# A change to a kernel

A Trainium2 kernel in raw Bass. Each change is traced through the code before it is run; then its result is given, and at the end why.

## The inputs

The reference program's inputs, by name, type and shape:

~~~text
x: float32 [4, 512, 128]
ctx_1024: float32 [4, 154, 128]
mask_BxS2_ff1: float32 [4, 154]
mask_Bx1xSxS2_ff0: float32 [4, 1, 512, 154]
L0_xattn_wq: float32 [128, 128]
L0_xattn_wk: float32 [128, 128]
L0_xattn_wv: float32 [128, 128]
L0_xattn_wo: float32 [128, 128]
L0_xattn_bo: float32 [128]
L0_xattn_ln_gamma: float32 [128]
L0_xattn_ln_beta: float32 [128]
L1_xattn_sa_wq: float32 [128, 128]
L1_xattn_sa_bq: float32 [128]
L1_xattn_sa_wk: float32 [128, 128]
L1_xattn_sa_bk: float32 [128]
L1_xattn_sa_wv: float32 [128, 128]
L1_xattn_sa_bv: float32 [128]
L1_xattn_sa_wo: float32 [128, 128]
L1_xattn_sa_bo: float32 [128]
L1_xattn_ca_wq: float32 [128, 128]
L1_xattn_ca_bq: float32 [128]
L1_xattn_ca_wk: float32 [128, 128]
L1_xattn_ca_bk: float32 [128]
L1_xattn_ca_wv: float32 [128, 128]
L1_xattn_ca_bv: float32 [128]
L1_xattn_ca_wo: float32 [128, 128]
L1_xattn_ca_bo: float32 [128]
L1_xattn_ln1_g: float32 [128]
L1_xattn_ln1_b: float32 [128]
L1_xattn_ln2_g: float32 [128]
L1_xattn_ln2_b: float32 [128]
L1_xattn_ln3_g: float32 [128]
L1_xattn_ln3_b: float32 [128]
L1_xattn_router_w: float32 [128, 8]
L1_xattn_router_b: float32 [8]
L1_xattn_e_w1: float32 [8, 128, 512]
L1_xattn_e_b1: float32 [8, 512]
L1_xattn_e_w2: float32 [8, 512, 128]
L1_xattn_e_b2: float32 [8, 128]
L2_xattn_ln1_g: float32 [128]
L2_xattn_ln1_b: float32 [128]
L2_xattn_ln2_g: float32 [128]
L2_xattn_ln2_b: float32 [128]
L2_xattn_ln3_g: float32 [128]
L2_xattn_ln3_b: float32 [128]
L2_xattn_a1_wq: float32 [128, 128]
L2_xattn_a1_wk: float32 [128, 128]
L2_xattn_a1_wv: float32 [128, 128]
L2_xattn_a1_wo: float32 [128, 128]
L2_xattn_a1_bo: float32 [128]
L2_xattn_a2_wq: float32 [128, 128]
L2_xattn_a2_wk: float32 [128, 128]
L2_xattn_a2_wv: float32 [128, 128]
L2_xattn_a2_wo: float32 [128, 128]
L2_xattn_a2_bo: float32 [128]
L2_xattn_ff_w1: float32 [128, 1024]
L2_xattn_ff_b1: float32 [1024]
L2_xattn_ff_w2: float32 [512, 128]
L2_xattn_ff_b2: float32 [128]
L2_xattn_d_q1: float32 [1]
L2_xattn_d_k1: float32 [1]
L2_xattn_d_v1: float32 [1]
L2_xattn_d_w1: float32 [1]
L2_xattn_d_q2: float32 [1]
L2_xattn_d_k2: float32 [1]
L2_xattn_d_v2: float32 [1]
L2_xattn_d_w2: float32 [1]
L3_xattn_ln1_w: float32 [128]
L3_xattn_ln2_w: float32 [128]
L3_xattn_Wq: float32 [128, 1024]
L3_xattn_Wk: float32 [128, 256]
L3_xattn_Wv: float32 [128, 256]
L3_xattn_Wo: float32 [1024, 128]
L3_xattn_Wgate: float32 [128, 512]
L3_xattn_Wup: float32 [128, 512]
L3_xattn_Wdown: float32 [512, 128]
~~~

## The kernel

This version passes the check below. Parts that the changes do not touch are left out, as marked.

~~~python
import concourse.bass as bass
import numpy as np
from concourse import mybir
from contextlib import ExitStack
B, TOKENS, CTX, D = 4, 512, 154, 128
P = 128
HEADS, HD = 16, 8
TILES = TOKENS // P
CTX_TAIL = CTX - P
GQ_HEADS, KV_HEADS, GQ_HD = 16, 4, 64
EXPERTS, FF = 8, 512
CH = FF // P
ROUND = 1.5 * 2.0 ** 23
HALF_ROUND = 1024.0
LOWEST = -1.0e30
STEPS = HEADS * 2
# ... lines 17 to 22 stand in the diff
        "L2_xattn_ln3_g", "L2_xattn_ln3_b", "L3_xattn_ln1_w", "L3_xattn_ln2_w"]
ROWS = ["L1_xattn_sa_bv", "L1_xattn_ca_bv",
        "L0_xattn_bo", "L1_xattn_sa_bo", "L1_xattn_ca_bo", "L2_xattn_a1_bo", "L2_xattn_a2_bo", "L2_xattn_ff_b2",
# ... lines 26 to 31 left out
class Attention:
    def __init__(self, index, name, cross, bias=False, masked=False, quant=0, causal=False, grouped=False):
        self.index, self.name, self.cross, self.bias, self.masked = index, name, cross, bias, masked
        self.quant, self.causal, self.grouped = quant, causal, grouped
        self.hT = (1, 2, 3, 5, 6, 8)[index]
        self.quant_base = (index - 3) * STEPS
        self.exact = index < 3
# ... lines 39 to 44 stand in the diff
        self.per_group = len(self.steps) // GROUPS
    def keys(self, p):
        return CTX if self.cross else (2 * P * (p + 1) if self.causal else TOKENS)
    def key_tiles(self, p):
# ... lines 49 to 56 stand in the diff
            if self.cross:
                out.append((g, [[(j, 0, 0, 0)] for j in range(4)] + [[(None, 1, 0, 0)]]))
# ... lines 59 to 66 left out
ATTNS = [Attention(0, "L0", cross=True, masked=True),
# ... lines 68 to 73 left out
UNITS = {i: [(g, b, pieces) for b, (g, units) in enumerate(z) for pieces in units] for i, z in BATCHES.items()}
UNIT_BASE, BATCH_BASE = {}, {}
units_so_far = batches_so_far = steps_so_far = 0
for a in ATTNS:
    a.base = steps_so_far
    steps_so_far += len(a.steps)
    if a.exact:
# ... lines 81 to 83 left out
KEY_BANKS = [(0, 1, 2), (3, 4, 5), (6, 7)]
ALL_STACKS = [len(KEY_BANKS) + PAIRS if a.cross else 2 * PAIRS for a in ATTNS[:3]]
STACK_BASE = [sum(ALL_STACKS[:i]) for i in range(3)]
# ... lines 87 to 97 stand in the diff
    return number, copied
CHUNK, COPIED = count_chunks()
# ... lines 100 to 105 left out
def build(nc, io, out):
    fp32, bf16, fp16, u32 = mybir.dt.float32, mybir.dt.bfloat16, mybir.dt.float16, mybir.dt.uint32
    ALU, ACT, AX = mybir.AluOpType, mybir.ActivationFunctionType, mybir.AxisListType
    ctx = ExitStack()
    with ctx:
        def sb(name, shape, dt=fp32):
            return ctx.enter_context(nc.sbuf_tensor(name, shape, dt))
        def sem(name):
            return ctx.enter_context(nc.semaphore(name))
        ident = sb("ident", [P, P])
        ident_half = sb("ident_half", [P, P], fp16)
# ... lines 117 to 125 left out
        sizes = sb("sizes", [P, 8])
        inv_sizes = sb("inv_sizes", [P, 8])
        exp_scale = sb("exp_scale", [P, 2])
        out_scale = sb("out_scale", [P, 2])
# ... lines 130 to 170 left out
        gq_qT = sb("gq_qT", [P, GQ_HEADS // 2, TOKENS])
        gq_o = sb("gq_o", [P, TILES, GQ_HEADS * GQ_HD])
        place = gq_qT[:, :, :].rearrange("p a b -> p (a b)").bitcast(bf16)
# ... lines 174 to 184 left out
        gq_v = sb("gq_v", [P, 2, KV_HEADS * GQ_HD])
        top_rows = gq_v[:, :, :].rearrange("p a b -> p (a b)").bitcast(bf16).rearrange("p (a q) -> p a q", a=2)
# ... lines 187 to 189 left out
        pad_rows = sb("pad_rows", [P, CTX], bf16)
        pad_terms = sb("pad_terms", [P, 3, CTX], bf16)
# ... lines 192 to 197 stand in the diff
        vf = sb("vf", [P, TILES, D])
        o = sb("o", [P, TILES, D])
        acc_sb = [z[:, :, :].rearrange("p a b -> p (a b)") for z in (vf, o)]
        pad_col = sb("pad_col", [P, 2])
        pad_col_add = sb("pad_col_add", [P, 2])
        codes = sb("codes", [P, 2, 2, TOKENS], fp16)
        place = codes[:, :, :, :].rearrange("p a b q -> p (a b q)").bitcast(fp32)
        shifted = place[:, 0:4 * CTX].rearrange("p (a b k) -> p a b k", a=2, b=2)
        turn = place.rearrange("p (a q) -> p a q", a=2)
# ... lines 207 to 216 stand in the diff
        total = sb("total", [P, TILES * HEADS])
        inv_total = sb("inv_total", [P, TILES * HEADS])
        oT = sb("oT", [P, TOKENS])
        gq_oT = gq_qT
        gq_kT = sb("gq_kT", [P, 2, KV_HEADS, CTX])
        ff_h = gq_qT[:, :, :].rearrange("p (a c) q -> p a c q", a=2)
# ... lines 223 to 233 left out
        score = [ctx.enter_context(nc.psum_tensor(f"score{i}", [P, 2, 512], fp32)) for i in range(2)]
        trans = [ctx.enter_context(nc.psum_tensor(f"trans{i}", [P, 512], fp32)) for i in range(2)]
        acc = ctx.enter_context(nc.psum_tensor("acc", [P, 512], fp32))
        misc = ctx.enter_context(nc.psum_tensor("misc", [P, 512], fp32))
# ... lines 238 to 268 left out
        q_ready = sem("q_ready")
        k_ready = sem("k_ready")
# ... lines 271 to 273 left out
        probs_ready = sem("probs_ready")
        inv_ready = sem("inv_ready")
        top_found = sem("top_found")
        codes_ready = sem("codes_ready")
        chunk_raised = sem("chunk_raised")
# ... lines 279 to 285 stand in the diff
        summed = sem("summed")
        parts_ready = sem("parts_ready")
# ... lines 288 to 305 left out
        gq_q_ready = sem("gq_q_ready")
# ... lines 307 to 337 left out
        def load_sequence(sp, one, arrived):
            col_dram = io["mask_BxS2_ff1"][one, :].rearrange("a k -> k a")
            for dst, src in [(x[:, :, :], x_dram[one, :, :, :].rearrange("a p t d -> p (a t) d")),
# ... lines 341 to 347 left out
                sp.dma_start(dst, src).then_inc(arrived, 16)
        with nc.Block() as once:
# ... lines 350 to 364 left out
            def _(act):
                act.wait_ge(weights_in, 16 * len(loads))
                for dst, src in late_loads:
                    act.dma_start(whole(dst), src).then_inc(late_weights_in, 16)
# ... lines 369 to 379 left out
            def _(sp):
                for dst, src in loads:
                    sp.dma_start(dst if isinstance(dst, bass.AP) else whole(dst), src).then_inc(weights_in, 16)
# ... lines 383 to 386 left out
            def _(pool):
# ... lines 388 to 390 left out
                nc.gpsimd.memset(gq_kT[:, :, :, :], 0.0)
                nc.gpsimd.memset(ctxT_tail4[:, :, :], 0.0)
# ... lines 393 to 398 stand in the diff
                nc.gpsimd.memset(v_cols[:, :, :, :], 0.0).then_inc(cleared, 1)
                nc.gpsimd.memset(v_tail[:, :, :], 0.0).then_inc(cleared, 1)
# ... lines 401 to 403 left out
                for i in range(2):
                    nc.gpsimd.memset(wide[:, :, i, :, 16 + HD * i:16 + HD * (i + 1)], 1.0)
            @once.vector
            def _(dve):
# ... lines 408 to 418 left out
                for j in range(4):
                    rows_j = slice(32 * j, 32 * j + CTX_TAIL)
                    for i in range(2):
                        at = i * (P + HD) + 32 * j + 16
# ... lines 423 to 439 left out
        def copy_chunk(copy, s, c, tiles):
            full = [k for k, m in tiles if m == P]
            if full:
                ins = copy(pT[:, s % 2, full[0]:full[-1] + 1, :],
                           trans[c % 2][:, 0:2 * P * len(full)].rearrange("p (k q) -> p k q", q=2 * P))
            if len(full) < len(tiles):
                at = 2 * P * len(full)
                ins = copy(pT[0:CTX_TAIL, s % 2, tiles[-1][0], :], trans[c % 2][0:CTX_TAIL, at:at + 2 * P])
            return ins
        with nc.Fori(0, B) as b:
          with nc.Block() as block:
# ... lines 451 to 460 left out
            def _(pe):
                def raise_tiles(src):
                    for t in range(TILES):
                        ins = nc.tensor.transpose(misc[:, t * P:(t + 1) * P], src[:, t, :], ident[:, :])
                    return ins
# ... lines 466 to 571 left out
                def scores(a, i):
                    p, h = a.steps[i]
                    if i >= 2:
                        pe.wait_ge(top_ready if a.masked else probs_ready,
                                   (a.base if a.masked else a.quant_base) + i - 1)
                    for j in range(2):
                        t = 2 * p + j
                        n = a.keys(p)
                        dst = one_bank(i, j) if a.grouped else score[i % 2][:, j, 0:n]
                        if a.grouped:
                            q, k = gq_qT[:, h // 2, :], gq_kT[:, h % 2, h // (GQ_HEADS // KV_HEADS), :]
                        else:
                            r = 32 * (h // 4)
                            q, k = qT_codes[r:r + 32, :], k4_codes[r:r + 32, h % 4, :]
                        ins = nc.tensor.matmul(dst, q[:, t * P:(t + 1) * P], k[:, 0:n], start=True, stop=True)
                    ins.then_inc(scores_ready, 1)
# ... lines 588 to 599 left out
                def scores_transposed(a, u):
# ... lines 601 to 604 left out
                    if u >= 2:
                        pe.wait_ge(expT_ready, at - 1)
# ... lines 607 to 629 left out
                def weigh_batch(a, b):
# ... lines 631 to 634 left out
                    if b == 0:
                        pe.wait_ge(v_spread, sum(6 if z.cross else 2 * TILES for z in ATTNS[:a.index + 1]))
# ... lines 637 to 640 left out
                    for n, ((j, k, q0, c0), src) in enumerate(sorted(pieces, key=lambda z: z[0][1])):
                        src = src[:, c0:c0 + TOKENS - q0]
                        if j is None:
                            at = g % 2 * P
# ... lines 645 to 657 left out
                def attend_exact(a):
                    own = not a.cross
# ... lines 660 to 673 left out
                    per = len(UNITS[a.index]) // GROUPS
                    b = 0
                    for g in range(GROUPS):
                        sent = 0
                        for n in range(per):
# ... lines 679 to 691 left out
                            if n == per - 2 and g + 1 < GROUPS:
                                raise_tops(a, g + 1)
                    pe.wait_ge(top_ready, a.base + len(a.steps))
                    raise_norm(a, 0)
                    while b < len(BATCHES[a.index]):
                        weigh_batch(a, b)
                        b += 1
# ... lines 699 to 708 stand in the diff
                            pe.wait_ge(chunk_copied[who], n)
# ... lines 710 to 747 stand in the diff
                                                  gq_o[:, 2 * p + j, c * P:(c + 1) * P], ident[:, :])
                    ins.then_inc(oT_raised, 1)
                    if k:
# ... lines 751 to 785 stand in the diff
                        ins = nc.tensor.matmul(acc_t[:, t, :], oT[:, t * P:(t + 1) * P], attn_w[a.index][:, 3, :],
                                               start=True, stop=True)
                    ins.then_inc(wo_ready, 1)
                def ups(w, c, bank):
                    return nc.tensor.matmul(bank, w[:, c * P:(c + 1) * P], hT[:, :], start=True, stop=True)
                def downs(bank, h, w):
# ... lines 792 to 796 left out
                def experts():
# ... lines 798 to 809 left out
                    def down(e):
# ... lines 811 to 813 left out
                        downs(trans[e % 2], ff_h[:, e % 2, :, :], e_w2[:, e, :, :]).then_inc(down_raised, 1)
                    up(0)
                    for e in range(EXPERTS):
# ... lines 817 to 830 left out
                        if e == 5:
                            pe.wait_ge(ctx_normed, 1)
                            raise_context(ctx_n, misc).then_inc(ctxT_raised, 1)
                        down(e)
                def feed_forward(n, w_g, w_u, w_d):
# ... lines 836 to 843 left out
                    downs(trans[0], ff_h[:, 0, :, :], w_d).then_inc(ff_down_raised, 1)
                def grouped_project_context():
                    pe.wait_ge(ctx_nT_ready, 1)
                    for g in range(KV_HEADS):
                        at = slice((g % 2) * CTX, (g % 2 + 1) * CTX)
# ... lines 849 to 857 left out
                def grouped_project():
                    pe.wait_ge(hT_ready, 8)
                    pe.wait_ge(k_ready, 3)
                    for c in range(GQ_HEADS // 2):
# ... lines 862 to 865 left out
                        at = slice(c * P, (c + 1) * P)
# ... lines 867 to 869 left out
                raise_context(ctx_in, trans[0]).then_inc(ctxT_raised, 1)
                raise_tiles(x).then_inc(normedT_raised, 1)
                pe.wait_ge(ctxT_ready, 1)
                for a in ATTNS[:3]:
# ... lines 874 to 876 left out
                    attend_exact(a)
# ... lines 878 to 880 left out
                raise_normed(5)
                own, cross = ATTNS[3:5]
# ... lines 883 to 895 stand in the diff
                feed_forward(0, ff_w1[:, FF:], ff_w1[:, 0:FF], ff_w2)
                grouped_project_context()
                raise_normed(8)
                grouped_project()
                attend(ATTNS[5])
                grouped_wo(GQ_HEADS - 1)
# ... lines 902 to 905 left out
            def _(act):
# ... lines 907 to 932 left out
                def copy_key_bank(a, n):
                    act.wait_ge(select_raised, STACK_BASE[a.index] + n + 1)
                    of, pairs = KEY_BANKS[n], len(KEY_BANKS[n])
                    src = up_bank[n][:, 0:pairs * CTX].rearrange("p (c k) -> p c k", k=CTX)
# ... lines 937 to 945 left out
                def copy_stack(a, n):
                    c = n // 2
                    act.wait_ge(select_raised, STACK_BASE[a.index] + n + 1)
                    bank = up_bank[n] if n < 4 else trans[n % 2] if n < 8 else misc
# ... lines 950 to 956 left out
                def attend_exact(a):
                    units = UNITS[a.index]
                    per = len(units) // GROUPS
                    half = len(BATCHES[a.index]) // 2
                    def copy_acc(x):
                        act.wait_ge(weighed, BATCH_BASE[a.index] + half * (x + 1))
                        nc.scalar.copy(acc_sb[x], acc[:, :]).then_inc(acc_copied, 1)
# ... lines 964 to 968 left out
                    for u, (g, b, pieces) in enumerate(units):
# ... lines 970 to 977 left out
                        nc.scalar.activation(expT[u % SLOTS], trans[u % 2][:, :], ACT.Exp, bias=bias)\
# ... lines 979 to 982 left out
                            copy_query_stack(a, 4 + 2 * g + n)
                        if g + 1 < GROUPS and n == per - 2:
# ... lines 985 to 991 stand in the diff
                            act.wait_ge(top_ready, a.base + i + 1)
                            if i >= 2:
                                if a.quant:
                                    act.wait_ge(codes_ready, a.quant_base + i - 1)
                                else:
                                    act.wait_ge(chunk_raised, CHUNK[a.index, i - 2][-1] + 1)
                            for j in range(2):
                                at = (2 * p + j) * HEADS + h
                                src = shifted[:, i % 2, j, :] if a.masked else score[i % 2][:, j, 0:n]
                                ins = nc.scalar.activation(
                                    probs[:, i % 2, j, 0:n], src, ACT.Exp, bias=minus_top[:, at:at + 1],
# ... lines 1003 to 1009 stand in the diff
                                who, _ = COPIED[c]
# ... lines 1011 to 1021 stand in the diff
                    act.wait_ge(shifted_logits, 1)
                    nc.scalar.activation(route[:, :, :], logits[:, :, :], ACT.Exp).then_inc(route_exp, 1)
                    act.wait_ge(gap_ready, 1)
                    nc.scalar.activation(r2[:, :], r1[:, :], ACT.Exp).then_inc(gap_exp, 1)
                    for e in range(EXPERTS):
# ... lines 1027 to 1033 left out
                        if e == 3:
                            act.wait_ge(combineT_raised, 1)
                            nc.scalar.copy(combineT[:, :], misc[0:EXPERTS, :]).then_inc(combineT_ready, 1)
                        if e == 6:
                            act.wait_ge(ctxT_raised, 2)
                            nc.scalar.activation(ctx_nT[:, :], misc[:, 0:CTX], ACT.Copy, scale=col("L3_xattn_ln1_w"))\
                                .then_inc(ctx_nT_ready, 1)
                def gates(n, func):
                    for c in range(CH):
                        act.wait_ge(gate_raised, n * CH + c + 1)
                        if c >= 2:
                            act.wait_ge(ff_h_ready, n * CH + c - 1)
# ... lines 1046 to 1054 stand in the diff
                nc.scalar.copy(ctxT[:, :], trans[0][:, 0:CTX]).then_inc(ctxT_ready, 1)
                features(1)
                for a in ATTNS[:3]:
# ... lines 1058 to 1070 left out
                    attend_exact(a)
                    features(a.index + 2)
                up_experts()
# ... lines 1074 to 1080 stand in the diff
                nc.scalar.copy(gq_v[:, 0, :], trans[1][:, 0:KV_HEADS * GQ_HD])
                nc.scalar.copy(gq_v[0:CTX_TAIL, 1, :], trans[1][0:CTX_TAIL, KV_HEADS * GQ_HD:]).then_inc(v_ready, 1)
                features(8)
                attend(ATTNS[5])
# ... lines 1085 to 1087 left out
            def _(dve):
                order = [0]
                def then(ins):
                    order[0] += 1
                    ins.then_inc(dve_order, 1)
                    dve.wait_ge(dve_order, order[0])
# ... lines 1094 to 1117 left out
                def spread_values(a, dst, src, i, j=None):
                    r = slice(src.start_partition(), src.start_partition() + src.shape[0])
                    def heads(z):
                        z = z.rearrange("p (a i j d) -> p a i j d", a=2, i=2, j=4)
                        return z[:, :, i, :, :] if j is None else z[:, :, :, j, :]
# ... lines 1123 to 1128 left out
                def rounded(a, dst, src, size, m=P):
                    s = 4 * (a.quant - 1) + size
                    then(nc.vector.tensor_scalar(dst, src, inv_sizes[0:m, s:s + 1], ROUND,
                                                 ALU.mult, ALU.add))
                    then(nc.vector.tensor_scalar(dst, dst, ROUND - 128.0, ROUND + 127.0, ALU.max, ALU.min))
                def value_codes(a):
                    dve.wait_ge(v_raised, a.index + 1)
# ... lines 1136 to 1142 stand in the diff
                    if a.quant:
                        for side in ("kq" if a.cross else "qk"):
                            dve.wait_ge(k_raised if side == "k" else q_raised, a.index + 1)
                            if side == "q":
                                rounded(a, qT[:, :], misc[:, :], 0)
                                nc.vector.tensor_scalar(qT_codes[:, :], qT[:, :], -ROUND, None, ALU.add)\
                                    .then_inc(q_ready, 1)
                            else:
# ... lines 1151 to 1154 left out
                                ins.then_inc(k_ready, 1)
                        return
                    def split(side, n):
                        src, p3 = {"q": qT, "k": kf}[side], parts[side]
# ... lines 1159 to 1172 left out
                    for c in range(2):
                        n = STACK_BASE[a.index] + (len(KEY_BANKS) + c + 1 if a.cross else 2 * c + 2)
                        bank = (up_bank[3], trans[0])[c] if a.cross else up_bank[2 * c + 1]
                        dve.wait_ge(select_raised, n)
                        nc.vector.tensor_copy(q_stack[:, c, :], bank[:, :]).then_inc(stacked["dve"], 1)
# ... lines 1178 to 1188 left out
                def split_tops(a, g):
                    tops = minus_top[:, :].rearrange("p (t h) -> p t h", h=HEADS)[:, :, 4 * g:4 * g + 4]
                    to = top_cols[:, g % 2, :, :, :]
# ... lines 1192 to 1199 left out
                def attend_exact(a):
# ... lines 1201 to 1209 left out
                    for t in range(TILES + 1):
                        if t < TILES:
                            at = slice(t * P, (t + 1) * P)
                            nc.vector.reciprocal(inv_sum[:, at], score[0][:, 1, at]).then_inc(dve_order, 1)
                        if t:
                            at = slice((t - 1) * P, t * P)
# ... lines 1216 to 1218 left out
                def top_exact(a, i):
# ... lines 1220 to 1222 left out
                    if a.cross:
                        dst = tops[:, :, 2 * n:2 * n + 2]
                        src = score[i % 2][:, :, 0:2 * CTX].rearrange("p s (j k) -> p s j k", j=2)
                    else:
                        dst, src = tops[:, :, n], score[i % 2][:, :, 0:P * (n + 1)]
                    nc.vector.tensor_reduce(dst, src, axis=AX.X, op=ALU.max, negate=True).then_inc(top_ready, 1)
                def top(a, i):
                    p, h = a.steps[i]
                    n = a.keys(p)
                    two = slice(2 * p, 2 * p + 2)
                    dst = minus_top[:, :].rearrange("p (t h) -> p t h", h=HEADS)[:, two, h]
                    raw = top_score[:, :].rearrange("p (t h) -> p t h", h=HEADS)[:, two, h]
                    dve.wait_ge(scores_ready, a.base + i + 1)
                    if a.grouped:
                        if i >= 2:
                            dve.wait_ge(probs_ready, a.quant_base + i - 1)
                        for j in range(2):
                            t = 2 * p + j
                            ins = nc.vector.tensor_tensor_reduce(
                                out=shifted[:, i % 2, j, :], in0=one_bank(i, j), in1=mask_add[:, t, :], scale=1.0,
                                scalar=-3.0e38, op0=ALU.add, op1=ALU.max,
                                accum_out=top_score[:, t * HEADS + h:t * HEADS + h + 1])
                        then(ins)
                        nc.vector.tensor_scalar(dst, raw, -1.0, None, ALU.mult).then_inc(top_ready, 1)
                    else:
                        nc.vector.tensor_reduce(raw, score[i % 2][:, :, 0:n], axis=AX.X, op=ALU.max, negate=True)\
                            .then_inc(top_found, 1)
                def invert(a, i):
                    p, h = a.steps[i]
# ... lines 1252 to 1264 stand in the diff
                    for j in range(2):
                        at = (2 * p + j) * HEADS + h
# ... lines 1267 to 1280 stand in the diff
                            for c, tiles in zip(CHUNK[a.index, s], a.chunks(p)):
                                if COPIED[c][0] != "dve":
# ... lines 1283 to 1313 stand in the diff
                        dve.wait_ge(out_written, (b + 1) * 16)
                    dst = x if 4 <= n <= 7 else y
# ... lines 1316 to 1322 stand in the diff
                    then(add_up(a.index + 1, acc_t))
                    norm(a.index + 1, y)
                dve.wait_ge(logits_raised, 1)
                then(nc.vector.tensor_tensor(logits[:, :, :],
                                             misc[:, 0:TILES * EXPERTS].rearrange("p (t e) -> p t e", t=TILES),
                                             router_b[:, :].unsqueeze(1).to_broadcast([P, TILES, EXPERTS]), ALU.add))
# ... lines 1329 to 1363 left out
                nc.vector.tensor_scalar(spread[:, 0:2], spread[:, 0:2], 1e-6, None, ALU.add).then_inc(ctx_stats, 1)
# ... lines 1365 to 1385 left out
                nc.vector.tensor_tensor(x[:, :, :], x[:, :, :], row_all(POST_BIAS[3]), ALU.add).then_inc(x_ready, 1)
# ... lines 1387 to 1425 left out
                ins.then_inc(k_ready, 1)
                for c in range(GQ_HEADS // 2):
                    dve.wait_ge(gq_q_raised, c + 1)
                    if c >= 2:
                        dve.wait_ge(gq_q_ready, c - 1)
                    elif c == 0:
                        dve.wait_ge(k_ready, 3)
# ... lines 1433 to 1443 left out
            def _(pool):
                order = [0]
                def then(ins):
                    order[0] += 1
                    ins.then_inc(pool_order, 1)
                    pool.wait_ge(pool_order, order[0])
# ... lines 1450 to 1464 left out
                def quantise(a):
                    def heads(z, i):
                        p, h = a.steps[i]
                        return z[:, :].rearrange("p (t h) -> p t h", h=HEADS)[:, 2 * p:2 * p + 2, h]
                    def scale_top(i):
                        pool.wait_ge(top_found, a.quant_base + i + 1)
                        nc.gpsimd.tensor_scalar(heads(minus_top, i), heads(top_score, i),
                                                exp_scale[:, a.quant - 1:a.quant], None, ALU.mult).then_inc(top_ready, 1)
                    scale_top(0)
                    for i in range(STEPS):
                        p, h = a.steps[i]
# ... lines 1476 to 1487 stand in the diff
                                                          inv_total[:, at:at + 1], HALF_ROUND, ALU.mult, ALU.add)
                        ins.then_inc(codes_ready, 1)
                def pads():
                    nc.gpsimd.tensor_scalar(pad_col_add[:, :], pad_col[:, :], -1.0, 1.0e10, ALU.add, ALU.mult)
                    then(nc.gpsimd.tensor_scalar(pad_add[:, :], pad_rep[:, :], -1.0, 1.0e10, ALU.add, ALU.mult))
# ... lines 1493 to 1502 left out
                def tails(a):
                    pool.wait_ge(stacked["act"], ACT_STACK_BASE[a.index] + len(KEY_BANKS))
                    two = k_half_ctx[:, :, :].rearrange("p (g z s) k -> p g z s k", z=2, s=2)
                    for s in range(2):
                        r = slice(s * STACK, (s + 1) * STACK)
                        for z in range(2):
                            at = z * P + 64 * z + 32 * s
# ... lines 1510 to 1545 left out
                for c in range(GQ_HEADS // 2):
                    pool.wait_ge(gq_q_turned, c + 1)
                    nc.gpsimd.tensor_tensor(gq_qT[:, c, :], gq_qT[:, c, :], turn[:, c % 2, :], ALU.add)\
                        .then_inc(gq_q_ready, 1)
# ... lines 1550 to 1558 left out
def constants():
# ... lines 1560 to 1566 left out
    for n in range(2):
        for i in range(2):
            for j in range(4):
                for d in range(HD):
                    at = (4 * (2 * n + i) + j) * HD + d
# ... lines 1572 to 1600 left out
~~~

## The check

Each version is built for the chip and then run in the instruction-level simulator with its race detector on. The run must end, and the outputs must be finite and agree with the reference within bounds. A version can fail by a data race, a semaphore race, a deadlock, NaN or inf, wrong values, a read of memory that it has not written, or a refusal by the build. The simulator fills memory that was never written with NaN and refuses most reads of bytes that still belong to an earlier tile.

## Change 1, to the kernel above

~~~diff
--- before.py
+++ after.py
@@ -17,6 +17,8 @@
 GROUPS = HEADS // 4
 PAIRS = HEADS // 2
 SLOTS = 12
+CODE_SLOTS = 8
+QUADS = STEPS // 4
 COLS = ["L1_xattn_sa_bq", "L1_xattn_sa_bk", "L1_xattn_ca_bq", "L1_xattn_ca_bk",
         "L0_xattn_ln_gamma", "L0_xattn_ln_beta", "L1_xattn_ln1_g", "L1_xattn_ln1_b", "L1_xattn_ln2_g",
         "L1_xattn_ln2_b", "L2_xattn_ln1_g", "L2_xattn_ln1_b", "L2_xattn_ln2_g", "L2_xattn_ln2_b",
@@ -39,6 +41,8 @@
         self.lag = 3 if quant else 2
         if self.exact:
             self.steps = [(c, n) for c in range(PAIRS) for n in range(2 if cross else TILES)]
+        elif quant:
+            self.steps = [(p, 4 * j + i) for p in range(2) for i in range(4) for j in range(4)]
         else:
             self.steps = [(p, h) for p in range(2) for h in range(HEADS)]
         self.base = 0
@@ -49,8 +53,8 @@
         n = self.keys(p)
         return [(k, min(P, n - k * P)) for k in range((n + P - 1) // P)]
     def chunks(self, p):
-        t, per = self.key_tiles(p), (4 if self.quant else 2)
-        return [t[i:i + per] for i in range(0, len(t), per)]
+        t = self.key_tiles(p)
+        return [t[i:i + 2] for i in range(0, len(t), 2)]
     def batches(self):
         out = []
         for g in range(GROUPS):
@@ -87,11 +91,11 @@
 ACT_STACK_BASE = [sum(ALL_STACKS[:i]) - 2 * i for i in range(3)]
 def count_chunks():
     number, copied, n, by = {}, [], 0, {"act": 0, "dve": 0}
-    for a in ATTNS[3:]:
+    for a in ATTNS[5:]:
         for i, (p, _) in enumerate(a.steps):
             number[a.index, i] = list(range(n, n + len(a.chunks(p))))
             for _ in a.chunks(p):
-                who = "act" if n % 2 and not a.quant else "dve"
+                who = "act" if n % 2 else "dve"
                 by[who] += 1
                 copied.append((who, by[who]))
                 n += 1
@@ -192,6 +196,7 @@
         pad_left = sb("pad_left", [P, CTX])
         v_cols = sb("v_cols", [P, TILES, HEADS, 32])
         v_tail = sb("v_tail", [P, 2, 2 * (P + HD)])
+        v_quant = sb("v_quant", [P, TILES, HEADS, 32], bf16)
         ctxT_tail4 = sb("ctxT_tail4", [P, 4, 32])
         probs = sb("probs", [P, 2, 2, TOKENS])
         qT, kf = probs[:, 1, 0, :], probs[:, 1, 1, :]
@@ -207,10 +212,9 @@
         expT = [gq_o[:, n // 2, n % 2 * TOKENS:(n % 2 + 1) * TOKENS] for n in range(8)] +\
             [probs[:, 0, 0, :], probs[:, 0, 1, :], turn[:, 0, :], turn[:, 1, :]]
         pT = k4_codes[:, :, :].rearrange("p a b -> p (a b)").bitcast(fp32).rearrange("p (a b q) -> p a b q", a=2, b=2)
-        place = gq_o[:, 2:4, :].rearrange("p a b -> p (a b)").bitcast(bf16)
-        pT_codes = place[:, 0:4 * TOKENS].rearrange("p (a b q) -> p a b q", a=2, b=TILES)
-        qT_codes = place[:, 4 * TOKENS:5 * TOKENS]
-        v_codes = place[:, 5 * TOKENS:6 * TOKENS].rearrange("p (t d) -> p t d", d=D)
+        pT_codes = gq_o[:, :, :].rearrange("p a b -> p (a b)").bitcast(bf16)\
+            .rearrange("p (a b q) -> p a b q", a=CODE_SLOTS, b=TILES)
+        qT_codes = gq_qT[:, :, :].rearrange("p a b -> p (a b)").bitcast(bf16)[:, 0:TOKENS]
         ff_g = gq_o[:, 2, :].rearrange("p (a q) -> p a q", a=2)
         top_score = sb("top_score", [P, TILES * HEADS])
         minus_top = sb("minus_top", [P, TILES * HEADS])
@@ -279,7 +283,10 @@
         chunk_copied = {"act": sem("chunk_copied_act"), "dve": sem("chunk_copied_dve")}
         pv_ready = sem("pv_ready")
         o_step_ready = sem("o_step_ready")
-        o_ready = sem("o_ready")
+        codes_raised = sem("codes_raised")
+        codes_copied = sem("codes_copied")
+        quad_weighed = sem("quad_weighed")
+        oT_scaled = sem("oT_scaled")
         oT_raised = sem("oT_raised")
         oT_ready = sem("oT_ready")
         wo_ready = sem("wo_ready")
@@ -393,6 +400,7 @@
                 nc.gpsimd.memset(k_half[:, :, :].rearrange("p h k -> p (h k)").bitcast(fp32), 0.0)
                 nc.gpsimd.memset(k_half_ctx[:, :, :].rearrange("p h k -> p (h k)").bitcast(fp32), 0.0)
                 nc.gpsimd.memset(k_tail[:, :, :], 0.0)
+                nc.gpsimd.memset(v_quant[:, :, :, :], 0.0)
                 nc.gpsimd.memset(top_cols[:, :, :, :, :], 0.0)
                 nc.gpsimd.memset(pad_rows[:, :], 0.0)
                 nc.gpsimd.memset(ones_pad[:, :], 0.0)
@@ -699,10 +707,7 @@
                     raise_norm(a, 1)
                 def transposes(a, i):
                     p, h = a.steps[i]
-                    if a.quant:
-                        pe.wait_ge(codes_ready, a.quant_base + i + 1)
-                    else:
-                        pe.wait_ge(probs_ready, a.quant_base + i + 1)
+                    pe.wait_ge(probs_ready, a.quant_base + i + 1)
                     for c, tiles in zip(CHUNK[a.index, i], a.chunks(p)):
                         if c >= 2:
                             who, n = COPIED[c - 2]
@@ -710,38 +715,30 @@
                         for slot, (k, m) in enumerate(tiles):
                             for j in range(2):
                                 at = slice((2 * slot + j) * P, (2 * slot + j + 1) * P)
-                                if a.quant:
-                                    ins = nc.tensor.transpose(trans[c % 2][:, :].bitcast(fp16)[0:m, at],
-                                                              codes[:, i % 2, j, k * P:k * P + m], ident_half[:, :])
-                                else:
-                                    ins = nc.tensor.transpose(trans[c % 2][0:m, at],
-                                                              probs[:, i % 2, j, k * P:k * P + m], ident[:, :])
+                                ins = nc.tensor.transpose(trans[c % 2][0:m, at],
+                                                          probs[:, i % 2, j, k * P:k * P + m], ident[:, :])
                         ins.then_inc(chunk_raised, 1)
                 def weigh(a, i):
                     p, h = a.steps[i]
                     for c in CHUNK[a.index, i]:
                         who, n = COPIED[c]
                         pe.wait_ge(chunk_copied[who], n)
-                    if a.grouped and i >= 2:
+                    if i >= 2:
                         pe.wait_ge(o_step_ready, i - 1)
                     tiles = a.key_tiles(p)
                     for j in range(2):
                         for k, m in tiles:
-                            src = (pT_codes if a.quant else pT)[0:m, i % 2, k, j * P:(j + 1) * P]
-                            if a.grouped:
-                                g = h // (GQ_HEADS // KV_HEADS)
-                                dst = (misc if i % 2 else acc)[:, j * GQ_HD:(j + 1) * GQ_HD]
-                                vals = gq_v[0:m, k, g * GQ_HD:(g + 1) * GQ_HD]
-                            else:
-                                dst = acc[:, (2 * p + j) * D + h * HD:(2 * p + j) * D + (h + 1) * HD]
-                                vals = v_codes[0:m, k, h * HD:(h + 1) * HD]
+                            src = pT[0:m, i % 2, k, j * P:(j + 1) * P]
+                            g = h // (GQ_HEADS // KV_HEADS)
+                            dst = (misc if i % 2 else acc)[:, j * GQ_HD:(j + 1) * GQ_HD]
+                            vals = gq_v[0:m, k, g * GQ_HD:(g + 1) * GQ_HD]
                             ins = nc.tensor.matmul(dst, src, vals, start=(k == 0), stop=(k == tiles[-1][0]))
                     ins.then_inc(pv_ready, 1)
                 def grouped_out(s):
                     k = s // 2
                     pe.wait_ge(o_step_ready, s + 1)
                     if k:
-                        pe.wait_ge(oT_ready, 2 + k)
+                        pe.wait_ge(oT_ready, k)
                     p, c = k // 8, k % 8
                     for j in range(2):
                         ins = nc.tensor.transpose(out_bank[:, j * P:(j + 1) * P],
@@ -751,35 +748,63 @@
                         grouped_wo(k - 1)
                 def grouped_wo(k):
                     p, c = k // 8, k % 8
-                    pe.wait_ge(oT_ready, 2 + k + 1)
+                    pe.wait_ge(oT_ready, k + 1)
                     for j in range(2):
                         ins = nc.tensor.matmul(wo_bank[:, (2 * p + j) * D:(2 * p + j + 1) * D],
                                                gq_oT[:, c, (2 * p + j) * P:(2 * p + j + 1) * P], gq_wo[:, c, :],
                                                start=(k == 0 and j == 0), stop=(k == GQ_HEADS - 1 and j == 1))
                     if k == GQ_HEADS - 1:
                         ins.then_inc(wo_ready, 1)
-                def attend(a):
-                    if a.grouped:
-                        pe.wait_ge(gq_q_ready, GQ_HEADS // 2)
-                    else:
-                        pe.wait_ge(q_ready, a.index - 2)
+                def raise_codes(a, i):
+                    p, h = a.steps[i]
+                    n = a.quant_base + i
+                    pe.wait_ge(codes_ready, n + 1)
+                    if i >= 2:
+                        pe.wait_ge(codes_copied, n - 1)
+                    for k, m in a.key_tiles(p):
+                        for j in range(2):
+                            at = slice((2 * k + j) * P, (2 * k + j + 1) * P)
+                            ins = nc.tensor.transpose(trans[n % 2][:, :].bitcast(fp16)[0:m, at],
+                                                      codes[:, i % 2, j, k * P:k * P + m], ident_half[:, :])
+                    ins.then_inc(codes_raised, 1)
+                def weigh_quad(a, n):
+                    p, i = n // 4, n % 4
+                    pe.wait_ge(codes_copied, a.quant_base + 4 * n + 4)
+                    tiles = a.key_tiles(p)
+                    for k, m in tiles:
+                        for j in range(4):
+                            ins = nc.tensor.matmul(acc[32 * j:32 * j + 32, 2 * P * p:2 * P * (p + 1)],
+                                                   v_quant[0:m, k, 4 * j + i, :],
+                                                   pT_codes[0:m, (4 * n + j) % CODE_SLOTS, k, :],
+                                                   start=(i == 0 and k == 0), stop=(i == 3 and k == tiles[-1][0]))
+                    ins.then_inc(quad_weighed, 1)
+                def attend_quant(a):
+                    pe.wait_ge(q_ready, a.index - 2)
                     pe.wait_ge(k_ready, a.index - 2)
-                    for i in range(STEPS + a.lag + (4 if a.grouped else 1)):
+                    for i in range(STEPS + a.lag + 1):
                         if i < STEPS:
                             scores(a, i)
-                        if i == a.lag and a.quant:
+                        if i == a.lag:
                             pe.wait_ge(v_ready, a.index - 2)
+                        if 0 <= i - a.lag < STEPS:
+                            raise_codes(a, i - a.lag)
+                        if i > a.lag and (i - a.lag) % 4 == 0:
+                            weigh_quad(a, (i - a.lag) // 4 - 1)
+                def attend(a):
+                    pe.wait_ge(gq_q_ready, GQ_HEADS // 2)
+                    pe.wait_ge(k_ready, a.index - 2)
+                    for i in range(STEPS + a.lag + 4):
+                        if i < STEPS:
+                            scores(a, i)
                         if 0 <= i - a.lag < STEPS:
                             transposes(a, i - a.lag)
                         if a.lag < i <= STEPS + a.lag:
                             weigh(a, i - a.lag - 1)
-                        if a.grouped and i >= a.lag + 4 and (i - a.lag) % 2:
+                        if i >= a.lag + 4 and (i - a.lag) % 2:
                             grouped_out(i - a.lag - 4)
                 def project_out(a):
                     if not a.exact:
-                        pe.wait_ge(o_ready, a.index - 2)
-                        raise_tiles(o).then_inc(oT_raised, 1)
-                        pe.wait_ge(oT_ready, a.index - 2)
+                        pe.wait_ge(oT_scaled, a.index - 2)
                     for t in range(TILES):
                         if a.exact:
                             pe.wait_ge(oT_tile_ready, TILES * a.index + t + 1)
@@ -883,13 +908,13 @@
                 project_queries(own)
                 project_keys(own)
                 project_values(own)
-                attend(own)
+                attend_quant(own)
                 project_out(own)
                 project_keys(cross)
                 project_values(cross)
                 raise_normed(6)
                 project_queries(cross)
-                attend(cross)
+                attend_quant(cross)
                 project_out(cross)
                 raise_normed(7)
                 pe.wait_ge(hT_ready, 7)
@@ -985,7 +1010,7 @@
                             copy_tops(g + 1)
                     copy_acc(1)
                 def attend(a):
-                    for i in range(STEPS + a.lag + (4 if a.grouped else 0)):
+                    for i in range(STEPS + a.lag + 4 if a.grouped else STEPS):
                         if i < STEPS:
                             p, h = a.steps[i]
                             n = a.keys(p)
@@ -1003,7 +1028,7 @@
                                     scale=exp_scale[:, a.quant - 1:a.quant] if a.quant else 1.0,
                                     accum_out=total[:, at:at + 1])
                             ins.then_inc(probs_ready, 1)
-                        if 0 <= i - a.lag < STEPS:
+                        if a.grouped and 0 <= i - a.lag < STEPS:
                             s = i - a.lag
                             p, h = a.steps[s]
                             for c, tiles in zip(CHUNK[a.index, s], a.chunks(p)):
@@ -1011,11 +1036,11 @@
                                 if who == "act":
                                     act.wait_ge(chunk_raised, c + 1)
                                     if s >= 2:
-                                        act.wait_ge(pv_ready, a.quant_base + s - 1)
+                                        act.wait_ge(pv_ready, s - 1)
                                     copy_chunk(nc.scalar.copy, s, c, tiles).then_inc(chunk_copied["act"], 1)
                         if a.grouped and i >= a.lag + 4 and (i - a.lag) % 2:
                             k = (i - a.lag - 4) // 2
-                            act.wait_ge(oT_raised, 2 + k + 1)
+                            act.wait_ge(oT_raised, k + 1)
                             nc.scalar.copy(gq_oT[:, k % 8, k // 8 * 2 * P:(k // 8 + 1) * 2 * P],
                                            out_bank[:, 0:2 * P]).then_inc(oT_ready, 1)
                 def up_experts():
@@ -1046,9 +1071,6 @@
                         bias = ffb_cols[:, CH + c:CH + c + 1] if n == 0 else 0.0
                         nc.scalar.activation(ff_g[:, c % 2, :], score[0][:, c % 2, :], func, bias=bias)\
                             .then_inc(gate_ready, 1)
-                def outputs(a):
-                    act.wait_ge(oT_raised, a.index - 2)
-                    nc.scalar.copy(oT[:, :], misc[:, :]).then_inc(oT_ready, 1)
                 act.wait_ge(ctxT_raised, 1)
                 nc.scalar.copy(ctxT_tail4[:, :, 0:CTX_TAIL],
                                trans[0][:, P:CTX].unsqueeze(1).to_broadcast([P, 4, CTX_TAIL]))
@@ -1074,7 +1096,6 @@
                 features(5)
                 for a in ATTNS[3:5]:
                     attend(a)
-                    outputs(a)
                     features(a.index + 3)
                 gates(0, ACT.Gelu)
                 act.wait_ge(v_raised, 6)
@@ -1136,7 +1157,14 @@
                     for k, m in ([(0, P), (1, CTX_TAIL)] if a.cross else [(slice(0, TILES), P)]):
                         bank = trans[1][:, :].rearrange("p (t d) -> p t d", t=TILES)[0:m, k, :]
                         rounded(a, vf[0:m, k, :], bank, 2, m)
-                        ins = nc.vector.tensor_scalar(v_codes[0:m, k, :], vf[0:m, k, :], -ROUND, None, ALU.add)
+                        for i in range(4):
+                            if a.cross:
+                                to = v_quant[0:m, k, :, :].rearrange("p (j i) c -> p j i c", i=4)[:, :, i, :]
+                                of = vf[0:m, k, :].rearrange("p (j i d) -> p j i d", i=4, d=HD)[:, :, i, :]
+                            else:
+                                to = v_quant[:, :, :, :].rearrange("p t (j i) c -> p (t j) i c", i=4)[:, :, i, :]
+                                of = vf[:, :, :].rearrange("p t (j i d) -> p (t j) i d", i=4, d=HD)[:, :, i, :]
+                            ins = nc.vector.tensor_scalar(to[:, :, HD * i:HD * (i + 1)], of, -ROUND, None, ALU.add)
                     ins.then_inc(v_ready, 1)
                 def project(a):
                     n = CTX if a.cross else TOKENS
@@ -1252,13 +1280,12 @@
                     two = slice(2 * p, 2 * p + 2)
                     t, v_ = (z[:, :].rearrange("p (t h) -> p t h", h=HEADS)[:, two, h] for z in (total, inv_total))
                     dve.wait_ge(probs_ready, a.quant_base + i + 1)
-                    if a.cross:
-                        then(nc.vector.tensor_scalar(t, t, sizes[:, 7:8], None, ALU.mult))
+                    then(nc.vector.tensor_scalar(t, t, sizes[:, 7:8], None, ALU.mult))
                     nc.vector.reciprocal(v_, t).then_inc(inv_ready, 1)
                 def grouped_step(a, i):
                     p, h = a.steps[i]
                     two = slice(2 * p, 2 * p + 2)
-                    dve.wait_ge(pv_ready, a.quant_base + i + 1)
+                    dve.wait_ge(pv_ready, i + 1)
                     t, v_ = (z[:, :].rearrange("p (t h) -> p t h", h=HEADS)[:, two, h] for z in (total, inv_total))
                     then(nc.vector.reciprocal(v_, t))
                     bank = (misc if i % 2 else acc)[:, 0:2 * GQ_HD].rearrange("p (j d) -> p j d", j=2)
@@ -1267,14 +1294,31 @@
                         ins = nc.vector.tensor_scalar(gq_o[:, 2 * p + j, h * GQ_HD:(h + 1) * GQ_HD], bank[:, j, :],
                                                       inv_total[:, at:at + 1], None, ALU.mult)
                     ins.then_inc(o_step_ready, 1)
+                def attend_quant(a):
+                    for i in range(STEPS + a.lag):
+                        if i < STEPS:
+                            top(a, i)
+                        if i == 1:
+                            value_codes(a)
+                        if a.cross and 1 <= i < STEPS + 1:
+                            invert(a, i - 1)
+                        if i >= a.lag:
+                            copy_codes(a, i - a.lag)
+                    dve.wait_ge(quad_weighed, QUADS * (a.index - 2))
+                    nc.vector.tensor_scalar(oT[:, :], acc[:, :], out_scale[:, a.quant - 1:a.quant], None, ALU.mult)\
+                        .then_inc(oT_scaled, 1)
+                def copy_codes(a, s):
+                    n, tiles = a.quant_base + s, len(a.key_tiles(0))
+                    dve.wait_ge(codes_raised, n + 1)
+                    if s >= CODE_SLOTS:
+                        dve.wait_ge(quad_weighed, QUADS * (a.index - 3) + (s - CODE_SLOTS) // 4 + 1)
+                    nc.vector.tensor_scalar(pT_codes[:, s % CODE_SLOTS, 0:tiles, :].rearrange("p k q -> p (k q)"),
+                                            trans[n % 2][:, :].bitcast(fp16)[:, 0:2 * P * tiles],
+                                            -HALF_ROUND, 255.0, ALU.add, ALU.min).then_inc(codes_copied, 1)
                 def attend(a):
                     for i in range(STEPS + a.lag + 2):
                         if i < STEPS:
                             top(a, i)
-                        if i == 1 and a.quant:
-                            value_codes(a)
-                        if a.quant and 1 <= i < STEPS + 1:
-                            invert(a, i - 1)
                         if 0 <= i - a.lag < STEPS:
                             s = i - a.lag
                             p, h = a.steps[s]
@@ -1283,31 +1327,10 @@
                                     continue
                                 dve.wait_ge(chunk_raised, c + 1)
                                 if s >= 2:
-                                    dve.wait_ge(pv_ready, a.quant_base + s - 1)
-                                if a.quant:
-                                    ins = copy_codes(s, c, tiles)
-                                else:
-                                    ins = copy_chunk(nc.vector.tensor_copy, s, c, tiles)
-                                ins.then_inc(chunk_copied["dve"], 1)
-                        if a.grouped and i >= a.lag + 2:
+                                    dve.wait_ge(pv_ready, s - 1)
+                                copy_chunk(nc.vector.tensor_copy, s, c, tiles).then_inc(chunk_copied["dve"], 1)
+                        if i >= a.lag + 2:
                             grouped_step(a, i - a.lag - 2)
-                    if not a.grouped:
-                        dve.wait_ge(pv_ready, a.quant_base + STEPS)
-                        ins = nc.vector.tensor_scalar(o[:, :, :].rearrange("p t d -> p (t d)"), acc[:, :],
-                                                      out_scale[:, a.quant - 1:a.quant], None, ALU.mult)
-                        ins.then_inc(o_ready, 1)
-                def copy_codes(s, c, tiles):
-                    bank = trans[c % 2][:, :].bitcast(fp16)
-                    full = [k for k, m in tiles if m == P]
-                    ins = nc.vector.tensor_scalar(pT_codes[:, s % 2, full[0]:full[-1] + 1, :],
-                                                  bank[:, 0:2 * P * len(full)].rearrange("p (k q) -> p k q", q=2 * P),
-                                                  -HALF_ROUND, 255.0, ALU.add, ALU.min)
-                    if len(full) < len(tiles):
-                        at = 2 * P * len(full)
-                        ins = nc.vector.tensor_scalar(pT_codes[0:CTX_TAIL, s % 2, tiles[-1][0], :],
-                                                      bank[0:CTX_TAIL, at:at + 2 * P], -HALF_ROUND, 255.0,
-                                                      ALU.add, ALU.min)
-                    return ins
                 def add_up(n, src):
                     dve.wait_ge(resid_ready, n)
                     if n == 1:
@@ -1316,7 +1339,7 @@
                     return nc.vector.tensor_tensor(dst[:, :, :], src, resid[:, :, :], ALU.add)
                 def sublayer(a):
                     project(a)
-                    (attend_exact if a.exact else attend)(a)
+                    (attend_exact if a.exact else attend_quant)(a)
                     dve.wait_ge(wo_ready, a.index + 1)
                 for a in ATTNS[:3]:
                     sublayer(a)
@@ -1476,12 +1499,14 @@
                         n = a.keys(p)
                         if i + 1 < STEPS:
                             scale_top(i + 1)
-                        pool.wait_ge(inv_ready, a.quant_base + i + 1)
-                        if not a.cross:
-                            then(nc.gpsimd.tensor_scalar(heads(inv_total, i), heads(inv_total, i),
-                                                         inv_sizes[:, 3:4], None, ALU.mult))
+                        if a.cross:
+                            pool.wait_ge(inv_ready, i + 1)
+                        else:
+                            pool.wait_ge(probs_ready, a.quant_base + i + 1)
+                            then(nc.gpsimd.tensor_tensor(heads(inv_total, i), inv_sizes[:, 3:4].to_broadcast([P, 2]),
+                                                         heads(total, i), ALU.divide))
                         if i >= 2:
-                            pool.wait_ge(chunk_raised, CHUNK[a.index, i - 2][-1] + 1)
+                            pool.wait_ge(codes_raised, a.quant_base + i - 1)
                         for j in range(2):
                             at = (2 * p + j) * HEADS + h
                             ins = nc.gpsimd.tensor_scalar(codes[:, i % 2, j, 0:n], probs[:, i % 2, j, 0:n],
~~~

### Trace

1. Hunks in order.
 - Constants: `CODE_SLOTS = 8`, `QUADS = 8`.
 - `steps` of the quant attentions become (p, 4j+i), ordered p, i, j. `chunks` is always two tiles. `count_chunks` covers `ATTNS[5:]` only.
 - SBUF: new `v_quant` [P,4,16,32] bf16, 4096 bytes. `pT_codes` moves over all of `gq_o`, `qT_codes` to the start of `gq_qT`, and `v_codes` goes.
 - Semaphores: `o_ready` goes; `codes_raised`, `codes_copied`, `quad_weighed`, `oT_scaled` come. Pool clears `v_quant`.
 - PE: `transposes`/`weigh` serve only grouped; `raise_codes`, `weigh_quad`, `attend_quant` are added; `project_out` waits `oT_scaled`; the `oT_ready` offsets of 2 go.
 - ACT: `outputs` goes; `attend` runs STEPS trips for quant.
 - DVE: `value_codes` spreads into `v_quant`; `attend_quant` and a one-instruction `copy_codes` are added; `invert` is for cross only.
 - Pool: own attention divides from `total`; `codes` slots are freed by `codes_raised`.

2. Shapes. `gq_o` holds 4·1024 fp32 = 8192 bf16; `pT_codes` is 8·4·256 = 8192. `qT_codes` is 512 bf16 of `gq_qT`. In `value_codes` for own, t stride 512 equals 4·128 for (j), so "(t j)" merges; in `vf`, 128 = 4·32 merges too. Each write is [P,16,8] on both sides. Cross has [m,4,8] on both sides.

3. Does the quad put heads in the right rows? Head 4j+i has nonzero weights only in columns 8i..8i+7, and its output starts at partition 32j, so it lands on row 32j+8i = 8(4j+i), its place in D. Step 4n+j is (p=n//4, head 4j+n%4), matching `v_quant[..., 4 * j + i, :]` and slot (4n+j)%8. The other 24 columns stay zero from the Pool memset; DVE rewrites only the 8-wide diagonal blocks. Values are right.

4. Accumulation bits in `acc`. Start is `i == 0 and k == 0`, once per j, clearing quadrant j of the bank. For p=0, i=1..3 add on columns 0:256. At n=4 the start clears the bits of the whole quadrant, but columns 0:256 are finished and clearing bits leaves data. The Trainium skill's PSUM page makes groups in different quadrants independent. Output starts 0/32/64/96 are legal column tiles; 256 columns fit a bank.

5. `raise_codes` against `copy_codes`. n = quant_base+i; i=2 waits `codes_copied` >= n-1, meaning step i-2 has left bank `trans[n % 2]`. i=0,1 have no such wait. Own: PE reaches i=0 after `v_ready` 1, and `k_ready` 1. Cross: PE passed `oT_scaled`, which DVE issues after `quad_weighed` 8, itself after 32 copies; the cross keys and values projected since are covered by its waits for `k_ready` 2 and `v_ready` 2. Both banks are free.

6. `copy_codes` slots. s=8 waits `quad_weighed` 1 (own), freeing steps 0..3. s=12 waits 2; s=31 waits (23)//4+1 = 6, quad 5 = steps 20..23. In cross, 8 is added; s<8 is covered by the earlier wait for 8. A PE semaphore on the quad's last matmul suffices, since matmuls complete in order.

7. Deadlock? PE trip t issues scores(t), raise_codes(t-3), and a quad at t-3 = 4,8,..,32. Trip 7: scores(7) needs probs 5; raise 4 needs copy 2; quad 0 needs copies 0..3, made by DVE trips 3..6. DVE trip 6 needs only scores(6), already issued. DVE trip 11 wants quad 0, issued in PE trip 7. Last: DVE trip 34 copies 31; PE trip 35 (range 36) weighs quad 7 with wait quant_base+32. Pool step i needs `top_found` i+2 and codes_raised of i-2; DVE has run top(i+1) by then. No cycle.

8. Pool own path. `probs_ready` quant_base+i+1 orders `total` after ACT; `then` orders the divide before the [P,1] reads of `inv_total`. The divide has operands [P,2],[P,2], all SBUF, giving inv_size/total as before. Cross: `inv_ready` i+1 with `invert` now counted only in cross: values 1..32. DVE's cross write of `inv_total` follows own's last codes through `quad_weighed`. The Trainium skill does not list ALU divide on this engine; no printed rule forbids it.

9. Removed waits. `project_out` and `outputs` gave `oT_raised`/`oT_ready` two increments; grouped now uses k, k+1 and k+1, which matches. `pv_ready` now comes only from grouped: s-1 and i+1 match 32 increments. `o_ready` has no printed user left. The clears are not in the diff although `o_ready` vanished, so no list naming it can exist; how clearing is done is left out.

10. Grouped c=0,1 now have no copy wait. The old waits named copies of cross, long done. `trans[1]` holds the values until ACT copies `gq_v`; ACT's `probs_ready` comes later in its queue, and `transposes` waits for it. Numbering stays even-based (64 chunks removed), so banks and copiers alternate as before.

11. Aliases. `qT_codes` is written by DVE after `q_raised`, behind PE's exact work; grouped queries and `ff_h` come after cross. `gq_o[:, 0:2]` was `expT`, read by PE before own's `codes_raised`. `oT` is rewritten by DVE after `wo_ready` of the previous sublayer. `v_quant` for cross is written after own's quads. These are closed.

12. Cross tail in `copy_codes`: tiles = 2, so it reads all 128 partitions of fp16 columns 0:512, while `raise_codes` writes only rows 0:26 of columns 256:512. Rows 26..127 are stale. Were they written? Own filled the full 1024 fp16 columns, so yes. `weigh_quad` takes `[0:m]` with m=26, so the stale copies never enter a sum. Are they finite? In `trans[1]` the cross value projection touches fp32 columns 128:256 only in rows 0:26; own's codes remain, finite. In `trans[0]`, if keys are projected there (lines left out), fp32 columns 128:154 of all rows read as fp16 halves, some with NaN patterns. They would reach only unread SBUF rows, but a strict finiteness check on the way could object.

13. Space: `v_quant` adds 4 KiB; the total cannot be formed from the printed lines.

14. Weighing: order, slots, counts and bits all close. The riskiest new access is the full-height cross read of `trans`; `pT_codes[0:m, ...]` closes it for the outputs. Remaining risks are a NaN seen in that stale region, then space or the divide at build. A pass is the forecast.

Verdict before the run: it passes the check (chance of passing: 66 in 100).

### Result

The version was refused by the build.

~~~text
AssertionError: tensor_tensor on nc.gpsimd: divide with in0 dt.float32, in1 dt.float32 and out dt.float32 has no Pool-engine datapath: with a floating-point out the Pool engine runs only pow, or add, subtract and mult on floating-point inputs (neuron-cc: NCC_IBIR766 "the Pool engine only supports pow/add/subtract/mult for float TensorTensor", or NCC_IXCG966 / NCC_IXCG083 when in0 is a 32- or 64-bit integer); use nc.vector.tensor_tensor
  line 1624, in kernel: build(nc, io, out)
  line 1466, in build: @block.gpsimd
  line 1560, in _: quantise(ATTNS[3])
  line 1506, in quantise: then(nc.gpsimd.tensor_tensor(heads(inv_total, i), inv_sizes[:, 3:4].to_broadcast([P, 2]),
~~~

## Trying a fix

The message names a `tensor_tensor` on `nc.gpsimd` with operation divide and fp32 in0, in1 and out: with a floating-point output the Pool engine runs only pow, add, subtract and mult. Its line 1506 is the divide in `quantise`, reached at line 1560 by `quantise(ATTNS[3])`. `inv_sizes`, `total` and `inv_total` all take the `sb` default fp32. The change set this off by replacing the own attention's multiply of a DVE reciprocal with `ALU.divide`. Step 8 saw the divide and judged it allowed. A repair must form the reciprocal on DVE and leave Pool a multiply. Three places move together: `invert` runs for both attentions, scaling `total` for cross only; Pool waits on `inv_ready`; and the count regains `a.quant_base`, since own now adds 32. No other printed line uses divide.

~~~diff
--- before.py
+++ after.py
@@ -1281,5 +1281,6 @@
                     t, v_ = (z[:, :].rearrange("p (t h) -> p t h", h=HEADS)[:, two, h] for z in (total, inv_total))
                     dve.wait_ge(probs_ready, a.quant_base + i + 1)
-                    then(nc.vector.tensor_scalar(t, t, sizes[:, 7:8], None, ALU.mult))
+                    if a.cross:
+                        then(nc.vector.tensor_scalar(t, t, sizes[:, 7:8], None, ALU.mult))
                     nc.vector.reciprocal(v_, t).then_inc(inv_ready, 1)
                 def grouped_step(a, i):
@@ -1301,5 +1302,5 @@
                         if i == 1:
                             value_codes(a)
-                        if a.cross and 1 <= i < STEPS + 1:
+                        if 1 <= i < STEPS + 1:
                             invert(a, i - 1)
                         if i >= a.lag:
@@ -1500,10 +1501,8 @@
                         if i + 1 < STEPS:
                             scale_top(i + 1)
-                        if a.cross:
-                            pool.wait_ge(inv_ready, i + 1)
-                        else:
-                            pool.wait_ge(probs_ready, a.quant_base + i + 1)
-                            then(nc.gpsimd.tensor_tensor(heads(inv_total, i), inv_sizes[:, 3:4].to_broadcast([P, 2]),
-                                                         heads(total, i), ALU.divide))
+                        pool.wait_ge(inv_ready, a.quant_base + i + 1)
+                        if not a.cross:
+                            then(nc.gpsimd.tensor_scalar(heads(inv_total, i), heads(inv_total, i),
+                                                         inv_sizes[:, 3:4], None, ALU.mult))
                         if i >= 2:
                             pool.wait_ge(codes_raised, a.quant_base + i - 1)
~~~

Pool now runs the multiply that passed before, on a reciprocal ordered by `inv_ready`, whose counts run 1..32 for own and 33..64 for cross. DVE trip i inverts step i-1, which needs only scores already issued, so own follows the order that cross already had and no cycle appears. The refusal came while building, so it may hide a later fault: the full-height cross read of `trans` in `copy_codes` over rows 26..127, or something in the new quad matmuls. Chance of passing: 73 in 100.

The patched version produced NaN or inf.

~~~text
NonfiniteError: trans0 has 83 nan elements, 0.12664794921875%
~~~

### A second try, on top of the first

The first fault is gone: the build ended and the simulator ran. Another fault, which the refusal had hidden, now shows. The message gives 83 NaN elements in `trans0`, 0.1266 percent, hence 65536 elements: 128 rows of 512 fp16. That is the read in `copy_codes` for cross, where `tiles` is 2. For k=1 `raise_codes` writes only rows 0:26, so rows 26..127 of fp16 columns 256:512 hold older data. Likely these are cross keys in fp32 columns 128:154: 102 rows times 26 low halves, one pattern in 32 a NaN, gives about 83. Step 12 named this danger. The change's merged one-instruction copy set it off. A repair must copy full tiles at full height and the tail from `CTX_TAIL` rows only, with the increment on the last copy.

~~~diff
--- before.py
+++ after.py
@@ -1310,11 +1310,17 @@
                         .then_inc(oT_scaled, 1)
                 def copy_codes(a, s):
-                    n, tiles = a.quant_base + s, len(a.key_tiles(0))
+                    n, tiles = a.quant_base + s, len([k for k, m in a.key_tiles(0) if m == P])
+                    bank = trans[n % 2][:, :].bitcast(fp16)
                     dve.wait_ge(codes_raised, n + 1)
                     if s >= CODE_SLOTS:
                         dve.wait_ge(quad_weighed, QUADS * (a.index - 3) + (s - CODE_SLOTS) // 4 + 1)
-                    nc.vector.tensor_scalar(pT_codes[:, s % CODE_SLOTS, 0:tiles, :].rearrange("p k q -> p (k q)"),
-                                            trans[n % 2][:, :].bitcast(fp16)[:, 0:2 * P * tiles],
-                                            -HALF_ROUND, 255.0, ALU.add, ALU.min).then_inc(codes_copied, 1)
+                    ins = nc.vector.tensor_scalar(pT_codes[:, s % CODE_SLOTS, 0:tiles, :].rearrange("p k q -> p (k q)"),
+                                                  bank[:, 0:2 * P * tiles],
+                                                  -HALF_ROUND, 255.0, ALU.add, ALU.min)
+                    if a.cross:
+                        ins = nc.vector.tensor_scalar(pT_codes[0:CTX_TAIL, s % CODE_SLOTS, tiles, :],
+                                                      bank[0:CTX_TAIL, 2 * P * tiles:2 * P * (tiles + 1)],
+                                                      -HALF_ROUND, 255.0, ALU.add, ALU.min)
+                    ins.then_inc(codes_copied, 1)
                 def attend(a):
                     for i in range(STEPS + a.lag + 2):
~~~

Every element that cross now reads from `trans` was written by `raise_codes` of the same step: 128 rows of columns 0:256 and 26 rows of 256:512. `weigh_quad` reads the same `[0:m]` rows of `pT_codes`. Own keeps its single copy of four full tiles. Each step still adds one to `codes_copied`, on the later DVE instruction, as the version before the change did. What remains is a fault later in the run, in cross or the grouped attention. Chance of passing: 85 in 100.

The patched version passed the check.

The run confirms both patches together in the simulator, not on a chip; the first alone did not pass, and the second was not run alone. The second changes no value that reaches the outputs: it removes a read of stale elements that the finiteness check refused. Together they remove both faults, giving up the Pool divide, own's omitted `invert` and cross's one-instruction copy. "must form the reciprocal on DVE" is too strong: the message permits pow, untried. "needs only scores already issued" omits `probs_ready`, which needs Pool's tops and codes. `codes_copied` is new; earlier the increment was on `chunk_copied`. That the stale data were cross keys, and their bank and columns, rests on lines left out; the count of 83 fits this but does not prove it. "A repair must copy" the tail separately is also too strong: finite values in the rows that the merged copy reads would satisfy the check too.

## Why change 1 failed

The deciding rule comes from the message: a Pool `tensor_tensor` with floating-point output has no divide. Before the change, `nc.vector.reciprocal` formed the inverse and Pool only multiplied.

The second rule is the simulator's: the whole floating-point input of a DVE `tensor_scalar` must be finite, even where its result is never used. Separate copies of full tiles and tail kept to written rows before the change. `weigh_quad` reads `[0:m]`, so the stale values could not enter the outputs.

On a chip. The build refuses this version, so no program exists and nothing reaches a chip.

The trace in hindsight. Step 8 went wrong. It found the right instruction and the right operands, then closed on "no printed rule forbids it." Silence was taken as permission. The operands' shapes and memory were checked, but whether the Pool engine has the operation was not.

The printed code gave a warning. The only other Pool `tensor_tensor` printed uses `ALU.add`. That does not prove the rule, but with the DVE reciprocal it shows `ALU.divide` as a new form for this engine. Step 14 did list the divide as a remaining build risk, yet ranked it last.

Step 12 found the second fault before any run, and step 14 ranked it first among the remaining risks. Both were right that the stale values stay out of the outputs, but the forecast of a pass gave too little weight to a check that reads the whole input. The first try carried the same risk and left the line as it was. The patched version removes that read.

Step 7 is wrong that DVE trip 6 "needs only scores(6)": copy 3 in that trip also waits for `codes_raised`, which PE raises in its trip 6 after Pool's codes of step 3. The order still closes. Step 11 is wrong that `ff_h` comes only after cross: the experts use it too (`downs(trans[e % 2], ff_h[:, e % 2, :, :], ...)`), and ACT runs `up_experts()` before it attends `ATTNS[3:5]`, so that earlier use of `gq_qT` also had to be closed. The counts recomputed from steps 6, 7 and 10 hold, including `quad_weighed` 6 at s = 31 and the 64 removed chunks.

To carry over. When a change moves arithmetic to the Pool engine or fuses two operations there, check the exact triple of instruction, ALU operation and dtypes. A floating-point `tensor_tensor` with `ALU.divide` is refused on Pool, while the reciprocal on DVE followed by a Pool `tensor_scalar` multiply builds. When copies are merged into one, check that every element the merged copy reads has been written and is finite in the dtype of the read, even where its result goes unused.
